# A change to a kernel

A Trainium2 kernel in Tile for eight cores. Each change is traced through the code before it is run; then its result is given, and at the end why.

## The inputs

From the reference program:

~~~python
kernel_name = 'mk_metaformer_d1_conv_nchw1024_r2_adc235'
~~~

The reference program's inputs, by name, type and shape, before any split over the cores:

~~~text
x: bfloat16 [4, 512, 24, 24]
L0_conv_global_token: bfloat16 [1, 1, 128]
L0_conv_in_proj_w: bfloat16 [512, 128]
L0_conv_conv_w: bfloat16 [256, 4]
L0_conv_conv_b: bfloat16 [256]
L0_conv_x_proj_w: bfloat16 [40, 256]
L0_conv_dt_proj_w: bfloat16 [256, 8]
L0_conv_dt_proj_b: bfloat16 [256]
L0_conv_A_log: bfloat16 [256, 16]
L0_conv_D: bfloat16 [256]
L0_conv_out_proj_w: bfloat16 [128, 256]
L0_ffn_memory_tokens: bfloat16 [256, 128, 512]
L0_ffn_memory_router: bfloat16 [512, 256]
~~~

## The kernel

This version passes the check below.

~~~python
import numpy as np
import concourse.bass as bass
from concourse import mybir
DT = mybir.dt
ACT = mybir.ActivationFunctionType
OP = mybir.AluOpType
F32, BF, F16, U32, I32 = DT.float32, DT.bfloat16, DT.float16, DT.uint32, DT.int32
UNITS = [384, 480, 480, 480, 480]
CHUNKS = [(0, 0, 384), (1, 0, 480), (2, 0, 480), (3, 0, 480), (4, 0, 288), (4, 288, 192)]
NST = 16
HW = 576
LOOK = 10
DVE_HC = set(range(92, 96))
LAG = 5
def input_shard_spec():
    batch = ("core_a", "core_b")
    return {
        "x": (batch, None, None, None),
        "L0_conv_dt_proj_w": ("hbm", None),
        "L0_conv_dt_proj_b": ("hbm",),
        "L0_conv_A_log": ("hbm", None),
        "L0_conv_D": ("hbm",),
        "L0_conv_out_proj_w": (None, "hbm"),
    }
def kernel(tc, ins, outs):
    nc = tc.nc
    x = ins["x"]
    out = outs[0]
    NU, NCH = len(UNITS), len(CHUNKS)
    ut0 = [sum(UNITS[:i]) for i in range(NU)]
    uhw0 = [t // 4 for t in ut0]
    unhw = [t // 4 for t in UNITS]
    cL = [c[2] for c in CHUNKS]
    nhw = [c // 4 for c in cL]
    hw0 = [sum(nhw[:i]) for i in range(NCH)]
    n8 = [n // 8 for n in nhw]
    groups = [list(range(8))]
    from contextlib import ExitStack
    es = ExitStack()
    with es:
        def sb(name, bufs=1):
            return es.enter_context(tc.tile_pool(name=name, bufs=bufs))
        cst = sb("cst")
        wk2 = sb("wk2", 2)
        wk3 = sb("wk3", 3)
        wk4 = sb("wk4", 4)
        wdA = sb("wdA", LOOK + 2)
        whc = sb("whc", LAG + 3)
        ps = es.enter_context(tc.tile_pool(name="ps", bufs=1, space=bass.MemoryType.PSUM))
        psd = es.enter_context(tc.tile_pool(name="psd", bufs=3, space=bass.MemoryType.PSUM))
        def misc(shape, name):
            return ps.tile(shape, F32, name=name, tag="misc", bufs=4)
        def py_tile(shape):
            return ps.tile(shape, F32, name="py", tag="py", bufs=1)
        rcv0 = cst.tile([128, 8, 4], F32, name="rcv0")
        snd1 = [cst.tile([128, 8, 4 * n8[i]], BF, name=f"snd1_{i}") for i in range(NCH)]
        rcv1 = [cst.tile([128, 8, 4 * n8[i]], BF, name=f"rcv1_{i}") for i in range(NCH)]
        res = [cst.tile([128, 16, nhw[i]], BF, name=f"res_{i}") for i in range(NCH)]
        snd2 = [cst.tile([128, 16, n8[i]], BF, name=f"snd2_{i}") for i in range(NCH)]
        rcv3 = cst.tile([128, 8, 256], BF, name="rcv3")
        cdram = [nc.dram_tensor(f"c_scr{i}", [NST, UNITS[i]], BF) for i in range(NU)]
        shared = [rcv0[:], rcv3[:]] + [t[:] for t in rcv1] + [t[:] for t in res]
        cc = es.enter_context(tc.collective(replica_groups=groups, shared_outs=shared, sems=2 + 2 * NCH))
        s_e0, s_e3 = cc.sems[0], cc.sems[1]
        s_e1 = cc.sems[2:2 + NCH]
        s_e2 = cc.sems[2 + NCH:2 + 2 * NCH]
        es.enter_context(tc.manual_schedule())
        xv = x[0].rearrange("(c r) h w -> c r (h w)", r=4)
        xt = cst.tile([128, 4, HW], BF, name="xt")
        alog = cst.tile([128, NST], BF, name="alog")
        nc.scalar.dma_start(out=alog[:], in_=ins["L0_conv_A_log"][:, :])
        nc.sync.dma_start(out=xt[:, :, 0:unhw[0]], in_=xv[:, :, 0:unhw[0]])
        w_all = cst.tile([128, 4, 128], BF, name="w_all")
        nc.sync.dma_start(out=w_all[:], in_=ins["L0_conv_in_proj_w"][:, :].rearrange("(b e) d -> e b d", b=4))
        cw_all = cst.tile([128, 2, 4], BF, name="cw_all")
        nc.sync.dma_start(out=cw_all[:], in_=ins["L0_conv_conv_w"][:, :].rearrange("(b e) k -> e b k", b=2))
        cb_all = cst.tile([128, 2, 1], BF, name="cb_all")
        nc.sync.dma_start(out=cb_all[:], in_=ins["L0_conv_conv_b"][:].rearrange("(b e o) -> e b o", b=2, o=1))
        tok = cst.tile([128, 1], BF, name="tok")
        nc.sync.dma_start(out=tok[:], in_=ins["L0_conv_global_token"][0].rearrange("o d -> d o"))
        xw_all = cst.tile([40, 2, 128], BF, name="xw_all")
        nc.sync.dma_start(out=xw_all[:], in_=ins["L0_conv_x_proj_w"][:, :].rearrange("j (b e) -> j b e", b=2))
        dtw = cst.tile([128, 8], BF, name="dtw")
        nc.sync.dma_start(out=dtw[:], in_=ins["L0_conv_dt_proj_w"][:, :])
        dtb = cst.tile([128, 1], BF, name="dtb")
        nc.sync.dma_start(out=dtb[:], in_=ins["L0_conv_dt_proj_b"][:].unsqueeze(1))
        nc.sync.dma_start(out=xt[:, :, unhw[0]:HW], in_=xv[:, :, unhw[0]:HW])
        dD = cst.tile([128, 1], BF, name="dD")
        nc.sync.dma_start(out=dD[:], in_=ins["L0_conv_D"][:].unsqueeze(1))
        wo = cst.tile([128, 128], BF, name="wo")
        nc.sync.dma_start(out=wo[:], in_=ins["L0_conv_out_proj_w"][:, :])
        mk = np.ones((8, 128, 2), np.float32)
        for s in range(8):
            for ci in range(2):
                for j in range(n8[ci]):
                    if 1 <= hw0[ci] + s * n8[ci] + j <= 128:
                        mk[s, [b * n8[ci] + j for b in range(4)], ci] = 0.0
        rtr = cst.tile([128, 4, 256], BF, name="rtr")
        nc.sync.dma_start(out=rtr[:], in_=ins["L0_ffn_memory_router"][:, :].rearrange("(c r) m -> c r m", r=4))
        pid = nc.sync.partition_id()
        r64 = nc.sync.snap((pid % 2) * 64)
        lnmask = cst.tile([128, 2], F32, name="lnmask")
        nc.sync.dma_start(out=lnmask[:], in_=nc.inline_tensor(mk, "k_mk")[bass.ds(pid, 1)].rearrange("o k c -> (o k) c"))
        ident = cst.tile([128, 128], BF, name="ident")
        nc.gpsimd.memset(ident[:], 1.0)
        nc.gpsimd.affine_select(
            out=ident[:], in_=ident[:], pattern=[[-1, 128]], compare_op=OP.is_equal, fill=0.0, base=0, channel_multiplier=1
        )
        cM1 = cst.tile([128, 128], F16, name="cM1")
        nc.vector.memset(cM1[:], -1.0 / 512)
        cM1w = cst.tile([128, 512], F16, name="cM1w")
        nc.vector.memset(cM1w[:], 0.0)
        ones512 = cst.tile([128, 1], BF, name="ones512")
        nc.vector.memset(ones512[:], 1.0 / 512)
        vpid = nc.vector.partition_id()
        vhalf = nc.vector.snap(vpid % 2)
        vother = nc.vector.snap((vpid + 1) % 2)
        vbatch = nc.vector.snap(vpid // 2)
        xn = cst.tile([128, 4 + 2304], F16, name="xn")
        nc.vector.memset(xn[:, 0:3], 0.0)
        hst = cst.tile([128, NST, 480], BF, name="hst")
        uT = [cst.tile([128, 2, 514], F16, name=f"u{k}") for k in range(3)]
        dtuT = [cst.tile([128, 514], BF, name=f"dtu{k}") for k in range(2)]
        pads = [cst.tile([128, 4, 4, 128], BF, name=f"pad{k}") for k in range(2)]
        nc.gpsimd.memset(pads[0][:], 0.0)
        for t_ in uT:
            nc.gpsimd.memset(t_[:, :, 480:514], 0.0)
        for t_ in dtuT:
            nc.gpsimd.memset(t_[:, 480:514], 0.0)
        cM0 = cst.tile([128, 128], F16, name="cM0")
        nc.vector.tensor_scalar(out=cM0[:], in0=ident[:], scalar1=-1.0 / 512, scalar2=None, op0=OP.add)
        id16 = cst.tile([128, 128], F32, name="id16")
        nc.vector.tensor_scalar(out=id16[:], in0=ident[:], scalar1=1.0 / 16, scalar2=None, op0=OP.mult)
        halfid = cst.tile([128, 128], BF, name="halfid")
        nc.vector.tensor_scalar(out=halfid[:], in0=ident[:], scalar1=0.5, scalar2=None, op0=OP.mult)
        mask64 = cst.tile([128, 64], BF, name="mask64")
        nc.vector.tensor_tensor(mask64[:], ident[:, 0:64], ident[:, 64:128], op=OP.add)
        m32 = cst.tile([128, 32], BF, name="m32")
        nc.vector.tensor_tensor(m32[:], mask64[:, 0:32], mask64[:, 32:64], op=OP.add)
        mask32 = cst.tile([128, 32, 16], BF, name="mask32")
        nc.vector.tensor_copy(mask32[:], m32[:].unsqueeze(2).to_broadcast([128, 32, 16]))
        nc.gpsimd.memset(pads[1][:], 0.0)
        onesf = cst.tile([128, 128], F32, name="onesf")
        nc.gpsimd.memset(onesf[:], 1.0 / 512)
        one1 = cst.tile([1, 64], F32, name="one1")
        nc.gpsimd.memset(one1[:], 1.0)
        warm = cst.tile([128, 1], F32, name="warm")
        nc.scalar.activation(warm[:], ones512[:], ACT.Exp)
        ex0 = cst.tile([128, NST], F32, name="ex0")
        nc.scalar.activation(ex0[:], alog[:], ACT.Exp)
        nc.scalar.activation(warm[:], ones512[:], ACT.Silu)
        def spin(k):
            pw = misc([128, 512], "spin")
            for _ in range(k):
                nc.tensor.matmul(pw[:], cM1[:], cM1w[:], start=True, stop=True)
        st = {}
        epsT = cst.tile([128, 2], F32, name="epsT")
        nc.gpsimd.memset(epsT[:, 0:1], 1e-6)
        nc.gpsimd.memset(epsT[:, 1:2], 1e-5)
        def rsqrt16_pool(v, c, n, nm):
            a = wk3.tile([n, 1], F32, name=f"a_{nm}")
            y = wk3.tile([n, 3], F32, name=f"y_{nm}")
            b = wk3.tile([n, 2], F32, name=f"b_{nm}")
            nc.scalar.activation(a[:], v, ACT.Identity, bias=epsT[0:n, c:c + 1])
            yield 2
            nc.gpsimd.tensor_scalar(
                out=y[:, 0:1].bitcast(I32), in0=a[:].bitcast(I32), scalar1=-0.5, scalar2=float(0x5F3759DF), op0=OP.mult, op1=OP.add
            )
            yield 1
            for k, c_ in ((0, 3.0), (1, 12.0)):
                nc.gpsimd.tensor_scalar(out=b[:, k:k + 1], in0=y[:, k:k + 1], scalar1=y[:, k:k + 1], scalar2=a[:], op0=OP.mult, op1=OP.mult)
                yield 1
                nc.gpsimd.tensor_scalar(
                    out=y[:, k + 1:k + 2], in0=b[:, k:k + 1], scalar1=c_, scalar2=y[:, k:k + 1], op0=OP.subtract, op1=OP.mult
                )
                yield 1 + k
            return y[:, 2:3]
        def rsqrt16(v, eps, n, nm):
            a = wk3.tile([n, 1], F32, name=f"a_{nm}")
            y = wk3.tile([n, 3], F32, name=f"y_{nm}")
            b = wk3.tile([n, 2], F32, name=f"b_{nm}")
            nc.vector.tensor_scalar(out=a[:], in0=v, scalar1=eps, scalar2=None, op0=OP.add)
            yield 1
            nc.vector.tensor_scalar(
                out=y[:, 0:1].bitcast(I32), in0=a[:].bitcast(I32), scalar1=-0.5, scalar2=float(0x5F3759DF), op0=OP.mult, op1=OP.add
            )
            for k, c in ((0, 3.0), (1, 12.0)):
                yield 1
                nc.vector.scalar_tensor_tensor(out=b[:, k:k + 1], in0=y[:, k:k + 1], scalar=a[:], in1=y[:, k:k + 1], op0=OP.mult, op1=OP.mult)
                yield 1
                nc.vector.scalar_tensor_tensor(out=y[:, k + 1:k + 2], in0=b[:, k:k + 1], scalar=c, in1=y[:, k:k + 1], op0=OP.subtract, op1=OP.mult)
            return y[:, 2:3]
        def ln_in(j):
            n, h0_ = unhw[j], uhw0[j]
            pc = misc([128, 4, n], "pc")
            for r in range(4):
                for q in range(4):
                    nc.tensor.matmul(pc[:, r, :], (cM0 if q == r else cM1)[:], xt[:, q, h0_:h0_ + n], start=(q == 0), stop=(q == 3))
            yield 1
            sq = wk2.tile([128, 4, n], BF, name="sq")
            nc.scalar.activation(sq[:], pc[:], ACT.Square)
            yield 1
            pv = misc([128, 1 + n], "pv")
            for r in range(4):
                nc.tensor.matmul(pv[0:n, 0:1], sq[:, r, :], ones512[:], start=(r == 0), stop=(r == 3))
            yield 1 if j > 1 else 2
            if j < 2:
                y = yield from rsqrt16(pv[0:n, 0:1], 1e-6, n, "in")
                yield 1
            else:
                y = yield from rsqrt16_pool(pv[0:n, 0:1], 0, n, "in")
            nc.tensor.matmul(pv[:, 1:1 + n], y.to_broadcast([n, 128]), id16[0:n, 0:n], start=True, stop=True)
            yield 1
            rsb = wk2.tile([128, n], F32, name="rsb")
            nc.scalar.activation(rsb[:], pv[:, 1:1 + n], ACT.Copy)
            yield 2
            xo = xn[:, 4 + ut0[j]:4 + ut0[j] + UNITS[j]].rearrange("p (h q w s) -> p q s h w", q=2, w=24, s=2)
            pcv = pc[:].rearrange("p (q s) (h w) -> p q s h w", q=2, w=24)
            rsv = rsb[:].rearrange("p (h w) -> p h w", w=24)
            for q in range(2):
                for s in range(2):
                    nc.vector.tensor_tensor(xo[:, q, s], pcv[:, q, s], rsv, op=OP.mult)
        def in_proj(j):
            L = UNITS[j]
            o = 1 if j == 0 else 0
            lo = 0 if j == 0 else ut0[j] + 1
            Lc = L + o
            u = uT[j % 3]
            st[j] = dict(u=u, o=o, Lc=Lc)
            for b in range(2):
                pu = misc([128, Lc], "pu")
                for k in range(4):
                    nc.tensor.matmul(pu[:], wk[:, b, k, :], xn[:, lo + k:lo + k + Lc], start=(k == 0), stop=(k == 3))
                yield 1
                nc.scalar.activation(u[:, b, 0:Lc], pu[:], ACT.Silu, bias=cbf[:, b:b + 1])
        def z_of(j):
            L = UNITS[j]
            pz = misc([128, L], "pz")
            nc.tensor.matmul(pz[:], wzT[:], xn[:, 4 + ut0[j]:4 + ut0[j] + L], start=True, stop=True)
            yield 1
            g = wk3.tile([128, L], BF, name="g")
            nc.scalar.activation(g[:], pz[:], ACT.Silu)
            st[j]["g"] = g
        def dt_of(j):
            u, Lc = st[j]["u"], st[j]["Lc"]
            pd = misc([128, Lc], "pd")
            for b in range(2):
                nc.tensor.matmul(pd[:], wdt[:, b, :], u[:, b, 0:Lc], start=(b == 0), stop=(b == 1))
            yield 1
            dtt = wk4.tile([128, Lc], F32, name="dtt")
            nc.scalar.activation(dtt[:], pd[:], ACT.Softplus, bias=dtbf[:])
            st[j]["dt"] = dtt
        def c_of(j, eng):
            L, u, o = UNITS[j], st[j]["u"], st[j]["o"]
            pC = misc([16, L], "pC")
            for b in range(2):
                nc.tensor.matmul(pC[:], xwT[:, b, 24:40], u[:, b, o:o + L], start=(b == 0), stop=(b == 1))
            yield 1
            cs_ = wk2.tile([16, L], BF, name="c_sb")
            if eng is nc.vector:
                eng.tensor_copy(cs_[:], pC[:])
            else:
                eng.activation(cs_[:], pC[:], ACT.Copy)
            nc.sync.dma_start(out=cdram[j][:, :], in_=cs_[:])
            crep = wk2.tile([128, NST, L], BF, name="crep")
            for k in range(4):
                nc.sync.dma_start(
                    out=crep[:, 4 * k:4 * k + 4, :].rearrange("p n t -> p (n t)"),
                    in_=cdram[j][4 * k:4 * k + 4, :].rearrange("n t -> (n t)").unsqueeze(0).to_broadcast([128, 4 * L]),
                )
            st[j]["crep"] = crep
        def b_of(j, eng):
            L, u, o = UNITS[j], st[j]["u"], st[j]["o"]
            nb = (L + 127) // 128
            pB = misc([128, nb, 16], "pB")
            for k in range(nb):
                cs = slice(o + 128 * k, o + 128 * k + 128)
                for b in range(2):
                    nc.tensor.matmul(pB[:, k, :], u[:, b, cs], xwT[:, b, 8:24], start=(b == 0), stop=(b == 1))
            yield 1
            bT = wk2.tile([128, nb, 16], BF, name="bT")
            if eng is nc.vector:
                eng.tensor_copy(bT[:], pB[:])
            else:
                eng.activation(bT[:], pB[:], ACT.Copy)
            yield 2
            Bd = wk2.tile([128, nb, 32, 16], BF, name="Bd")
            st[j]["Bd"] = Bd
            for k in range(0, nb, 2):
                kk = min(2, nb - k)
                nc.vector.tensor_tensor(
                    Bd[:, k:k + kk],
                    mask32[:].unsqueeze(1).to_broadcast([128, kk, 32, 16]),
                    bT[:, k:k + kk, :].unsqueeze(2).to_broadcast([128, kk, 32, 16]),
                    op=OP.mult,
                )
                yield 1
        def dtu_of(j, eng):
            L, u, o, Lc, dtt = UNITS[j], st[j]["u"], st[j]["o"], st[j]["Lc"], st[j]["dt"]
            nb = (L + 127) // 128
            dtu = dtuT[j % 2]
            eng.tensor_tensor(dtu[:, 0:Lc], dtt[:], u[:, 0, 0:Lc], op=OP.mult)
            yield 2
            pad = pads[j % 2]
            halves = (nc.vector, nc.scalar) if j == 0 else (nc.scalar,)
            pTs = []
            for e_ in halves:
                pT = misc([128, nb, 128], "pT")
                for k in range(nb):
                    nc.tensor.matmul(pT[:, k, :], dtu[:, o + 128 * k:o + 128 * k + 128], ident[:], start=True, stop=True)
                pTs.append(pT)
            yield 1
            for a in range(4):
                rows = slice(32 * a, 32 * a + 32)
                e_, pT = halves[a % len(halves)], pTs[a % len(halves)]
                if e_ is nc.scalar:
                    nc.scalar.activation(pad[rows, 0:nb, a, :], pT[rows], ACT.Copy)
                else:
                    e_.tensor_copy(pad[rows, 0:nb, a, :], pT[rows])
            st[j]["pad"] = pad
        dAs, pbs, hcs = {}, {}, {}
        def decay(g):
            i, n = divmod(g, NST)
            j, off, L = CHUNKS[i]
            o = st[j]["o"] + off
            dA = wdA.tile([128, L], F32, name="dA")
            nc.scalar.activation(dA[:], st[j]["dt"][:, o:o + L], ACT.Exp, scale=Aneg[:, n:n + 1])
            dAs[g] = dA
        def inject(g):
            i, n = divmod(g, NST)
            j, off, L = CHUNKS[i]
            pb = psd.tile([128, L], F32, name="pb")
            pad, Bd = st[j]["pad"], st[j]["Bd"]
            for q in range(L // 32):
                k, a = divmod(q + off // 32, 4)
                nc.tensor.matmul(pb[:, 32 * q:32 * q + 32], pad[:, k, a, :], Bd[:, k, :, n], start=True, stop=True)
            pbs[g] = pb
        def scan(g):
            i, n = divmod(g, NST)
            j, off, L = CHUNKS[i]
            h = hst[:, n, 0:L]
            nc.vector.tensor_tensor_scan(h, dAs.pop(g)[:], pbs.pop(g)[:], st["h"][n], op0=OP.mult, op1=OP.add)
            st["h"][n] = hst[:, n, L - 1:L]
            hc = whc.tile([128, L], BF, name="hc")
            eng = nc.vector if g in DVE_HC else nc.gpsimd
            eng.tensor_tensor(hc[:], h, st[j]["crep"][:, n, off:off + L], op=OP.mult)
            hcs[g] = hc
        def readout(g):
            i, n = divmod(g, NST)
            j, off, L = CHUNKS[i]
            if n == 0:
                st["py", i] = py_tile([128, L])
                o = st[j]["o"] + off
                nc.tensor.matmul(st["py", i][:], diagD[:], st[j]["u"][:, 0, o:o + L], start=True, stop=False)
            nc.tensor.matmul(st["py", i][:], ident[:], hcs.pop(g)[:], start=False, stop=(n == NST - 1))
        def finish_chunk(i):
            j, off, L = CHUNKS[i]
            n = nhw[i]
            yg = wk2.tile([128, L], BF, name="yg")
            nc.vector.tensor_tensor(yg[:], st["py", i][:], st[j]["g"][:, off:off + L], op=OP.mult)
            yield 1
            po = misc([128, 4, n], "po")
            ygv = yg[:].rearrange("p (h q w s) -> p q s h w", q=2, w=24, s=2)
            for r in range(4):
                nc.tensor.matmul(po[:, r, :], woT[:], ygv[:, r // 2, r % 2], start=True, stop=False)
                nc.tensor.matmul(po[:, r, :], halfid[:], xt[:, r, hw0[i]:hw0[i] + n], start=False, stop=True)
            yield 1
            pov = po[:].rearrange("p r (s j) -> p s r j", s=8)
            nc.scalar.activation(snd1[i][:].rearrange("p s (r j) -> p s r j", r=4), pov, ACT.Copy)
            yield 1
            inc = cc.remote_dma_broadcast_einops(rcv1[i][:], snd1[i][:], remote_sem=s_e1[i], rearrange="R p S f -> S p R f")
            if i == 0:
                e0 = cst.tile([128, 4], F32, name="e0")
                nc.vector.tensor_copy(e0[:], po[:, :, 0])
                yield 1
                inc0 = cc.remote_dma_broadcast_einops(rcv0[:], e0[:], remote_sem=s_e0, repeat="R p f -> S p R f")
            if i == NCH - 2:
                yield 3
            yield 3
            cc.wait_inc(s_e1[i], inc, acquire=[rcv1[i][:]])
            if i == 0:
                cc.wait_inc(s_e0, inc0, acquire=[rcv0[:]])
            m = n8[i]
            k = 4 * m
            last = i == NCH - 1
            rv = rcv1[i][:].rearrange("p (b e) f -> p b e f", e=2)
            if last:
                t = wk2.tile([128, 4, k], BF, name="t2")
                nc.vector.tensor_tensor(t[:], rv[:, :, 0], rv[:, :, 1], op=OP.add)
            def centered():
                pc = misc([128, 4, 4, m], "pc2")
                for r in range(4):
                    for q in range(4):
                        for e in range(2):
                            nc.tensor.matmul(
                                pc[:, r], (cM0 if q == r else cM1)[:], rv[:, :, e, q * m:(q + 1) * m],
                                start=(q == 0 and e == 0), stop=(q == 3 and e == 1),
                            )
                return pc[:].rearrange("p r b j -> p r (b j)")
            pc = centered()
            yield 1
            sq = wk2.tile([128, 4, k], BF, name="sq2")
            nc.scalar.activation(sq[:], pc, ACT.Square)
            yield 1
            pv = misc([128, 1 + k], "pv2")
            for r in range(4):
                nc.tensor.matmul(pv[0:k, 0:1], sq[:, r], ones512[:], start=(r == 0), stop=(r == 3))
            yield 1
            if last:
                y = yield from rsqrt16(pv[0:k, 0:1], 1e-5, k, "out")
            else:
                y = yield from rsqrt16_pool(pv[0:k, 0:1], 1, k, "out")
            if i < 2:
                ym = wk2.tile([k, 1], F32, name="ym")
                nc.gpsimd.tensor_tensor(ym[:], y, lnmask[0:k, i:i + 1], op=OP.mult)
                y = ym[:]
                yield 1
            if not last:
                pc = centered()
            nc.tensor.matmul(pv[:, 1:1 + k], y.to_broadcast([k, 128]), id16[0:k, 0:k], start=True, stop=True)
            yield 1
            rs = wk2.tile([128, k], F32, name="rsb2")
            nc.scalar.activation(rs[:], pv[:, 1:1 + k], ACT.Copy)
            yield 2
            ln = wk2.tile([128, 4, 4, m], BF, name="ln2")
            nc.vector.tensor_tensor(
                ln[:].rearrange("p r b j -> p r (b j)"),
                pc,
                rs[:].unsqueeze(1).to_broadcast([128, 4, k]),
                op=OP.mult,
            )
            yield 1
            lnv = ln[:].rearrange("p r b j -> p b r j")
            if last:
                tv = t[:].rearrange("p b (r j) -> p b r j", r=4)
                nc.vector.tensor_tensor(snd2[i][:].rearrange("p (b r) j -> p b r j", r=4), lnv, tv, op=OP.add)
            else:
                pS = misc([128, 4, 4 * m], "pS")
                nc.tensor.matmul(pS[:], ident[:], rv[:, :, 0], start=True, stop=False)
                nc.tensor.matmul(pS[:], ident[:], rv[:, :, 1], start=False, stop=False)
                nc.tensor.matmul(pS[:].rearrange("p b (r j) -> p b r j", r=4), ident[:], lnv, start=False, stop=True)
                yield 1
                nc.scalar.activation(snd2[i][:].rearrange("p (b r) j -> p b (r j)", r=4), pS[:], ACT.Copy)
                yield 1
            inc = 0
            for q in range(2):
                a = slice(8 * q, 8 * q + 8)
                inc += cc.remote_dma_broadcast_einops(
                    res[i][:, a, :].rearrange("p a (s j) -> p a s j", s=8), snd2[i][:, a, :], remote_sem=s_e2[i],
                    repeat="R p a j -> S p a R j",
                )
            yield 4
            cc.wait_inc(s_e2[i], inc, acquire=[res[i][:]])
            if i >= 2:
                yield from store(i)
        ov = out.rearrange("b (c r) h w -> c b r (h w)", r=4)
        def store_one(i, b):
            (nc.scalar if i == NCH - 1 and b % 2 else nc.sync).dma_start(
                out=ov[:, b, :, hw0[i]:hw0[i] + nhw[i]], in_=res[i][:, 4 * b:4 * b + 4, :]
            )
        def store(i):
            for b in range(4):
                store_one(i, b)
            yield 0
        def router():
            own = rcv0[:].rearrange("p (b e) r -> p b e r", e=2)[:, bass.ds(vbatch, 1)]
            t0 = cst.tile([128, 4], F32, name="t0")
            nc.vector.tensor_tensor(t0[:], own[:, 0, 0], own[:, 0, 1], op=OP.add)
            yield 1
            pm = misc([128, 4], "pm")
            nc.tensor.matmul(pm[:, 0:4], onesf[:], t0[:], start=True, stop=True)
            yield 4
            mean = cst.tile([128, 1], F32, name="mean")
            nc.vector.reduce_sum(mean[:], pm[:], axis=mybir.AxisListType.X)
            yield 1
            xc = cst.tile([128, 4], F32, name="xc0")
            nc.vector.tensor_scalar(out=xc[:], in0=t0[:], scalar1=mean[:], scalar2=None, op0=OP.subtract)
            yield 1
            sq = cst.tile([128, 4], F32, name="sq0")
            nc.vector.tensor_tensor(sq[:], xc[:], xc[:], op=OP.mult)
            yield 1
            pv = misc([128, 4], "pv0")
            nc.tensor.matmul(pv[:], onesf[:], sq[:], start=True, stop=True)
            yield 4
            var = cst.tile([128, 1], F32, name="var0")
            nc.vector.reduce_sum(var[:], pv[:], axis=mybir.AxisListType.X)
            yield 1
            rstd = yield from rsqrt16_pool(var[:], 1, 128, "r")
            yield 6
            x0 = cst.tile([128, 4], F32, name="x0")
            nc.vector.tensor_scalar(out=x0[:], in0=xc[:], scalar1=rstd, scalar2=1.0 / 16, op0=OP.mult, op1=OP.mult)
            yield 1
            xh = cst.tile([128, 4], BF, name="xh")
            nc.vector.tensor_copy(xh[:], x0[:])
            yield 1
            xl = cst.tile([128, 4], BF, name="xl")
            nc.vector.tensor_tensor(xl[:], x0[:], xh[:], op=OP.subtract)
            yield 1
            psc = misc([1, 256], "psc")
            k = 0
            for v in (xh, xl):
                for r in range(4):
                    nc.tensor.matmul(psc[:], v[:, r:r + 1], rtr[:, r, :], start=(k == 0), stop=(k == 7))
                    k += 1
            yield 4
            sc = cst.tile([1, 256], F32, name="sc")
            nc.vector.tensor_copy(sc[:], psc[:])
            yield 1
            top = cst.tile([1, 8], F32, name="top")
            idx = cst.tile([1, 8], U32, name="idx")
            nc.vector.max(top[:], sc[:])
            yield 1
            nc.vector.max_index(idx[:], top[:], sc[:])
            yield 1
            mem = cst.tile([128, 4, 512], BF, name="mem")
            mt = ins["L0_ffn_memory_tokens"]
            for k in range(8):
                v = nc.sync.value_load(idx[0:1, k:k + 1], min_val=0, max_val=255)
                nc.sync.dma_start(
                    out=mem[64 * (k % 2):64 * (k % 2) + 64, k // 2, :],
                    in_=mt[bass.ds(v, 1), bass.ds(r64, 64), :].rearrange("o t d -> (o t) d"),
                )
            st["mem"] = mem
            nm = cst.tile([1, 1], F32, name="nm")
            nc.vector.tensor_scalar(out=nm[:], in0=top[:, 0:1], scalar1=-1.0, scalar2=None, op0=OP.mult)
            yield 1
            ex = cst.tile([1, 8], F32, name="ex")
            nc.scalar.activation(ex[:], top[:], ACT.Exp, bias=nm[:])
            yield 2
            sm = cst.tile([1, 1], F32, name="sm")
            nc.vector.reduce_sum(sm[:], ex[:], axis=mybir.AxisListType.X)
            yield 1
            rc = cst.tile([1, 1], F32, name="rc")
            nc.vector.reciprocal(rc[:], sm[:])
            yield 1
            wts = cst.tile([1, 2, 4], F32, name="wts")
            nc.vector.tensor_scalar(
                out=wts[:].rearrange("p e k -> p k e"), in0=ex[:].rearrange("p (k e) -> p k e", e=2), scalar1=rc[:], scalar2=None, op0=OP.mult
            )
            yield 1
            pw = misc([128, 4], "pwt")
            nc.tensor.matmul(pw[0:64, :], one1[:], wts[:, 0, :], start=True, stop=True)
            nc.tensor.matmul(pw[64:128, :], one1[:], wts[:, 1, :], start=True, stop=True)
            yield 4
            wcol = cst.tile([128, 4], F32, name="wcol")
            nc.vector.tensor_copy(wcol[:], pw[:])
            yield 1
            st["wcol"] = wcol
        def combine():
            mem, wcol = st["mem"], st["wcol"]
            wd = cst.tile([128, 4, 64], BF, name="wd")
            for k in range(4):
                nc.vector.tensor_scalar(out=wd[:, k, :], in0=mask64, scalar1=wcol[:, k:k + 1], scalar2=None, op0=OP.mult)
            yield 1
            pm = misc([128, 4, 64], "pmem")
            for r in range(4):
                for k in range(4):
                    nc.tensor.matmul(
                        pm[:, r, :], mem[:, k, :].rearrange("p (c r) -> p r c", r=4)[:, r], wd[:, k, :], start=(k == 0), stop=(k == 3)
                    )
            cm = cst.tile([128, 256], BF, name="cm")
            nc.scalar.activation(cm[:], pm[:].rearrange("p r t -> p (r t)"), ACT.Copy)
            yield 1
            inc = cc.remote_dma_broadcast_einops(rcv3[:], cm[:], remote_sem=s_e3, repeat="R p f -> S p R f")
            yield 6
            cc.wait_inc(s_e3, inc, acquire=[rcv3[:]])
            yield 1
            for i in range(2):
                yield from add_memory(i)
        def add_memory(i):
            lo, hi = max(1, hw0[i]), min(129, hw0[i] + nhw[i])
            for b in range(4):
                dst = res[i][:, 4 * b:4 * b + 4, lo - hw0[i]:hi - hw0[i]]
                pM = misc([128, 4, hi - lo], "pM")
                for e in range(2):
                    a, z = max(lo, 1 + 64 * e), min(hi, 65 + 64 * e)
                    if a >= z:
                        continue
                    src = rcv3[:, 2 * b + e, :].rearrange("p (r t) -> p r t", r=4)[:, :, a - 1 - 64 * e:z - 1 - 64 * e]
                    nc.tensor.matmul(pM[:, :, a - lo:z - lo], ident[:], dst[:, :, a - lo:z - lo], start=True, stop=False)
                    nc.tensor.matmul(pM[:, :, a - lo:z - lo], ident[:], src, start=False, stop=True)
                yield 1
                nc.scalar.activation(dst, pM[:], ACT.Copy)
                store_one(i, b)
                yield 1
        def run(gen):
            for _ in gen:
                pass
        def step(gen, k=1):
            for _ in range(k):
                next(gen, None)
        spin(5)
        ln0 = ln_in(0)
        step(ln0, 2)
        spin(1)
        step(ln0)
        cwf = cst.tile([128, 2, 4], F32, name="cwf")
        wp = cst.tile([128, 2, 128], BF, name="wp")
        cbf = cst.tile([128, 2], F32, name="cbf")
        xwp = cst.tile([40, 2, 128], BF, name="xwp")
        wz = cst.tile([128, 128], BF, name="wz")
        order = ((0, vhalf), (1, vother))
        for s, v in order:
            nc.vector.tensor_copy(cwf[:, s:s + 1, :], cw_all[:, bass.ds(v, 1), :])
        diag = cst.tile([128, 2, 4, 128], BF, name="diag")
        def cdiag(s, k):
            nc.vector.tensor_scalar(out=diag[:, s, k, :], in0=ident[:], scalar1=cwf[:, s, k:k + 1], scalar2=None, op0=OP.mult)
        nc.vector.tensor_copy(wp[:, 0:1, :], w_all[:, bass.ds(vhalf, 1), :])
        for k in range(4):
            cdiag(0, k)
        wk = cst.tile([128, 2, 4, 128], F16, name="wk")
        def fold(s):
            pw = misc([128, 512], "pw")
            nc.tensor.matmul(pw[:], wp[:, s, :], diag[:, s].rearrange("p k e -> p (k e)"), start=True, stop=True)
            nc.scalar.activation(wk[:, s].rearrange("p k e -> p (k e)"), pw[:], ACT.Copy)
        fold(0)
        spin(2)
        nc.vector.tensor_copy(wp[:, 1:2, :], w_all[:, bass.ds(vother, 1), :])
        step(ln0)
        cdiag(1, 0)
        step(ln0)
        cdiag(1, 1)
        step(ln0)
        cdiag(1, 2)
        step(ln0)
        cdiag(1, 3)
        step(ln0)
        fold(1)
        for s, v in order:
            nc.vector.tensor_copy(cbf[:, s:s + 1].unsqueeze(2), cb_all[:, bass.ds(v, 1), :])
        step(ln0, 2)
        nc.vector.tensor_copy(xn[:, 3:4], tok[:])
        for s, v in order:
            nc.vector.tensor_copy(xwp[:, s:s + 1, :], xw_all[:, bass.ds(v, 1), :])
        px = misc([128, 512], "px")
        for s in range(2):
            nc.tensor.matmul(px[:, 40 * s:40 * s + 40], xwp[:, s, :], ident[0:40, 0:40], start=True, stop=True)
        nc.tensor.matmul(px[0:8, 128:256], dtw[:], ident[:], start=True, stop=True)
        spin(2)
        run(ln0)
        proj = in_proj(0)
        step(proj)
        xwT = cst.tile([128, 2, 40], BF, name="xwT")
        nc.vector.tensor_copy(xwT[:], px[:, 0:80].rearrange("p (a b) -> p a b", a=2))
        dtwT = cst.tile([8, 128], BF, name="dtwT")
        nc.vector.tensor_copy(dtwT[:], px[0:8, 128:256])
        pdw = misc([128, 512], "pdw")
        for s in range(2):
            nc.tensor.matmul(pdw[:, 128 * s:128 * s + 128], xwp[0:8, s, :], dtwT[:], start=True, stop=True)
        step(proj)
        wdt = cst.tile([128, 2, 128], F16, name="wdt")
        nc.vector.tensor_copy(wdt[:], pdw[:, 0:256].rearrange("p (a b) -> p a b", a=2))
        dtbf = cst.tile([128, 1], F32, name="dtbf")
        nc.vector.tensor_copy(dtbf[:], dtb[:])
        Aneg = cst.tile([128, NST], F32, name="Aneg")
        nc.vector.tensor_scalar(out=Aneg[:], in0=ex0[:], scalar1=-1.0, scalar2=None, op0=OP.mult)
        run(proj)
        nc.scalar.activation(warm[:], ones512[:], ACT.Softplus)
        run(dt_of(0))
        run(c_of(0, nc.vector))
        bgen = b_of(0, nc.vector)
        step(bgen, 2)
        pg = misc([128, 16], "pg")
        for b in range(2):
            nc.tensor.matmul(
                pg[:], st[0]["u"][:, b, 0:1].to_broadcast([128, 128]), xwT[:, b, 8:24], start=(b == 0), stop=(b == 1)
            )
        nc.scalar.activation(warm[:], ones512[:], ACT.Exp)
        ln1 = ln_in(1)
        step(ln1)
        dgen = dtu_of(0, nc.vector)
        step(dgen, 2)
        run(bgen)
        run(dgen)
        step(ln1)
        decay(0)
        step(ln1)
        dg = cst.tile([128, 1], F32, name="dg")
        nc.vector.tensor_copy(dg[:], dtuT[0][:, 0:1])
        h0 = cst.tile([128, 16], F32, name="h0")
        nc.vector.tensor_scalar(out=h0[:], in0=pg[:], scalar1=dg[:], scalar2=None, op0=OP.mult)
        st["h"] = [h0[:, n:n + 1] for n in range(NST)]
        Df = cst.tile([128, 1], F32, name="Df")
        diagD = cst.tile([128, 128], BF, name="diagD")
        wzT = cst.tile([128, 128], BF, name="wzT")
        woT = cst.tile([128, 128], BF, name="woT")
        def late_weights():
            nc.vector.tensor_copy(Df[:], dD[:])
            nc.vector.tensor_copy(wz[:].unsqueeze(1), w_all[:, bass.ds(vhalf + 2, 1), :])
            yield 1
            nc.vector.tensor_scalar(out=diagD[:], in0=ident[:], scalar1=Df[:], scalar2=None, op0=OP.mult)
            pt = misc([128, 512], "pt")
            nc.tensor.matmul(pt[:, 0:128], wz[:], ident[:], start=True, stop=True)
            nc.tensor.matmul(pt[:, 128:256], wo[:], ident[:], start=True, stop=True)
            yield 1
            nc.scalar.activation(wzT[:], pt[:, 0:128], ACT.Copy)
            nc.scalar.activation(woT[:], pt[:, 128:256], ACT.Copy)
        total = NST * NCH
        due = []
        def fast(gen, k):
            i = 0
            for d in gen:
                i += d
                if i >= k:
                    yield i // k
                    i %= k
        def at(g, gen):
            due.append([g, gen])
        def unit(j):
            st["hold"] = True
            yield from in_proj(j)
            if j == 1:
                yield from z_of(0)
            yield from z_of(j)
            yield from dt_of(j)
            st["hold"] = False
            at(g, b_of(j, nc.scalar))
            at(g, c_of(j, nc.scalar))
            at(g + 1, dtu_of(j, nc.gpsimd if j > 1 else nc.vector))
        at(0, late_weights())
        at(1, fast(ln1, 3))
        at(5, unit(1))
        for j in range(2, NU):
            b = NST * (j - 2)
            at(b - 2 if j > 2 else 2, ln_in(j))
            at(b + 17, unit(j))
        at(30, fast(router(), 3))
        at(54, combine())
        for i in range(NCH):
            at(NST * (i + 1) + LAG + 1, finish_chunk(i))
        nxt = 1
        def emit_decays(k):
            nonlocal nxt
            while k and nxt < total and nxt <= g + LOOK and not st.get("hold") and "dt" in st.get(CHUNKS[nxt // NST][0], {}):
                decay(nxt)
                nxt += 1
                k -= 1
        g = 0
        emit_decays(2)
        inject(0)
        inject(1)
        while g < total + LAG or due:
            for d in list(due):
                while d[0] <= g:
                    k = next(d[1], None)
                    if k is None:
                        due.remove(d)
                        break
                    d[0] += k
            emit_decays(2)
            if g + 2 < total:
                inject(g + 2)
            if g < total:
                scan(g)
            if 0 <= g - LAG < total:
                readout(g - LAG)
            g += 1
~~~

## The check

Each version is built for the chip and then run in the instruction-level simulator with its race detector on. The run must end, and the outputs must be finite and agree with the reference within bounds. A version can fail by a data race, a semaphore race, a deadlock, NaN or inf, wrong values, a read of memory that it has not written, or a refusal by the build. The simulator fills memory that was never written with NaN and refuses most reads of bytes that still belong to an earlier tile. Tile gives a tile its slot at its first write; tiles of one tag take their slots in the order in which the code first writes them, while other ready work may be reordered; a deadlock over slots is found when the kernel is built.

## Change 1, to the kernel above

~~~diff
--- before.py
+++ after.py
@@ -11,7 +11,7 @@
 HW = 576
 LOOK = 10
 DVE_HC = set(range(92, 96))
-LAG = 5
+LAG = 3
 def input_shard_spec():
     batch = ("core_a", "core_b")
     return {
@@ -199,6 +199,10 @@
             yield 1
             sq = wk2.tile([128, 4, n], BF, name="sq")
             nc.scalar.activation(sq[:], pc[:], ACT.Square)
+            if j > 1:
+                pcs = wk2.tile([128, 4, n], F16, name="pcs")
+                nc.scalar.activation(pcs[:], pc[:], ACT.Copy)
+                pc = pcs
             yield 1
             pv = misc([128, 1 + n], "pv")
             for r in range(4):
@@ -227,12 +231,22 @@
             Lc = L + o
             u = uT[j % 3]
             st[j] = dict(u=u, o=o, Lc=Lc)
+            pus = []
             for b in range(2):
                 pu = misc([128, Lc], "pu")
                 for k in range(4):
                     nc.tensor.matmul(pu[:], wk[:, b, k, :], xn[:, lo + k:lo + k + Lc], start=(k == 0), stop=(k == 3))
-                yield 1
+                    if k == 1 and j > 1:
+                        yield 1
+                pus.append(pu)
+                yield 1
+                if j > 1:
+                    continue
                 nc.scalar.activation(u[:, b, 0:Lc], pu[:], ACT.Silu, bias=cbf[:, b:b + 1])
+            if j > 1:
+                st["hold"] = True
+                for b, pu in enumerate(pus):
+                    nc.scalar.activation(u[:, b, 0:Lc], pu[:], ACT.Silu, bias=cbf[:, b:b + 1])
         def z_of(j):
             L = UNITS[j]
             pz = misc([128, L], "pz")
@@ -371,7 +385,7 @@
             inc = cc.remote_dma_broadcast_einops(rcv1[i][:], snd1[i][:], remote_sem=s_e1[i], rearrange="R p S f -> S p R f")
             if i == 0:
                 e0 = cst.tile([128, 4], F32, name="e0")
-                nc.vector.tensor_copy(e0[:], po[:, :, 0])
+                nc.scalar.activation(e0[:], po[:, :, 0], ACT.Copy)
                 yield 1
                 inc0 = cc.remote_dma_broadcast_einops(rcv0[:], e0[:], remote_sem=s_e0, repeat="R p f -> S p R f")
             if i == NCH - 2:
@@ -415,7 +429,7 @@
                 nc.gpsimd.tensor_tensor(ym[:], y, lnmask[0:k, i:i + 1], op=OP.mult)
                 y = ym[:]
                 yield 1
-            if not last:
+            if i < 2:
                 pc = centered()
             nc.tensor.matmul(pv[:, 1:1 + k], y.to_broadcast([k, 128]), id16[0:k, 0:k], start=True, stop=True)
             yield 1
@@ -496,13 +510,14 @@
             xl = cst.tile([128, 4], BF, name="xl")
             nc.vector.tensor_tensor(xl[:], x0[:], xh[:], op=OP.subtract)
             yield 1
+            yield 3
             psc = misc([1, 256], "psc")
             k = 0
             for v in (xh, xl):
                 for r in range(4):
                     nc.tensor.matmul(psc[:], v[:, r:r + 1], rtr[:, r, :], start=(k == 0), stop=(k == 7))
                     k += 1
-            yield 4
+            yield 7
             sc = cst.tile([1, 256], F32, name="sc")
             nc.vector.tensor_copy(sc[:], psc[:])
             yield 1
@@ -707,7 +722,7 @@
         def at(g, gen):
             due.append([g, gen])
         def unit(j):
-            st["hold"] = True
+            st["hold"] = j == 1
             yield from in_proj(j)
             if j == 1:
                 yield from z_of(0)
@@ -715,15 +730,15 @@
             yield from dt_of(j)
             st["hold"] = False
             at(g, b_of(j, nc.scalar))
-            at(g, c_of(j, nc.scalar))
-            at(g + 1, dtu_of(j, nc.gpsimd if j > 1 else nc.vector))
+            at(g + (j > 1), c_of(j, nc.scalar))
+            at(g + 1 + (j > 1), dtu_of(j, nc.gpsimd if j > 1 else nc.vector))
         at(0, late_weights())
         at(1, fast(ln1, 3))
         at(5, unit(1))
         for j in range(2, NU):
             b = NST * (j - 2)
-            at(b - 2 if j > 2 else 2, ln_in(j))
-            at(b + 17, unit(j))
+            at(b - 2 if j > 2 else 1, ln_in(j))
+            at(b + 16, unit(j))
         at(30, fast(router(), 3))
         at(54, combine())
         for i in range(NCH):
@@ -747,7 +762,7 @@
                         due.remove(d)
                         break
                     d[0] += k
-            emit_decays(2)
+            emit_decays(2 if nxt - g < 6 else 1)
             if g + 2 < total:
                 inject(g + 2)
             if g < total:
~~~

### Trace

1. The hunks in order.
- `LAG = 3`: shrinks `whc` from 8 to 6 slots, moves `readout` and every `finish_chunk` start two loops earlier.
- `ln_in`, j>1: ACT copies `pc` to an SBUF F16 tile `pcs` (`wk2`), and `pc` is rebound.
- `in_proj`, j>1: both `pu` tiles (`misc`) are built with yields between halves, and both Silus come at the end with `hold` set.
- `e0`: DVE copy becomes an ACT Copy of `po`.
- `centered()` is repeated only for i<2, so `pc2` of i=2..4 lives until `ln`.
- `router`: `yield 3` added, `yield 4` becomes 7.
- `unit`: `hold` starts true only for j=1; `c_of`, `dtu_of` one loop later for j>1.
- `ln_in(2)` starts at 1, `unit(j)` at b+16.
- `emit_decays` takes 2 or 1 per loop.

2. LAG and `hc`. `scan(g)` writes hc(g) in loop g; `readout(g - LAG)` reads hc(g-3) there. hc(g+6) reuses its slot three loops after that read, so 6 slots suffice.

3. `py` has one slot. Chunk i's last readout is in loop 16(i+1)+2, the next `py` is first written in 16(i+1)+3, and `yg` reads the old one in 16(i+1)+4. Does PE, blocked at that write, block DVE? For i=0, PE stops at the end of loop 19. By then `inject(21)` is issued, and DVE reaches `yg` in loop 20 after scan(19) only. `g` of unit 0 exists since loop 8. For i=1 the same holds at loops 35 and 36: router and `finish_chunk(0)` then only use GpSimd. For i=2,3,4 (52, 68, 84) no DVE item before `yg` needs a later matmul. It closes.

4. `pcs`. Size 4·120·2 = 960 bytes, two slots 1920; `whc` lost two slots of 960. Space is unchanged. `nc.scalar.activation(pcs[:], pc[:], ACT.Copy)` reads PSUM and writes SBUF, legal for ScalarE by the PSUM page of the Trainium skill. The read `pcv = pc[:]...` now names `pcs`, written 13 loops before. Values are centred inputs of order one, and `xn` is F16 anyway; rounding is harmless.

5. `ln_in(j>1)` starting at s: `pc` s, ACT s+1, `pv` s+2, second `pv` matmul s+11, `rsb` s+12, `xo` s+14. For j=2,3,4, s = 1, 14, 30, so `xo` falls at 15, 28, 44. `unit(j)` starts at 16, 32, 48. Every `xn` column is written before `in_proj` reads it.

6. The early `ln_in(2)`: in loop 1 live `misc` tiles are ln1's `pc` and `pv`, `pt` and the new `pc`, exactly four. `pt` goes by ACT in loop 2, the new `pc` too. ln1 ends in loop 4. The new `pv` in loop 3 finds a slot.

7. `in_proj(j>1)` from s: pu0 at s and s+1, pu1 at s+2 and s+3, Silus at s+4, `pz` s+4, `pd` s+5, Softplus s+6. `u` has no earlier reader: `z_of` reads `xn`, `dt_of` follows the Silus. uT[0] for j=3 was last read by unit 0's work. Open groups sit in separate banks, so no `first_mm` crosses another group.

8. Can four `misc` tiles all wait for later PE work? The tight place is unit 3. `finish_chunk(0)`: start 20, wait 27, `pv2` 29, its second matmul 39. ln4's `pv`: 32 to 41. pu0 from 32, pu1 from 34. The router takes `pv0` in loop 32, because `fast` groups xc, sq and the matmul with `yield 4` into one trip of weight 6; its `reduce_sum` comes in loop 34.
Loop 32 thus holds pv2, pv, pu0, pv0: four. In loop 34 unit 3 stands before the router in `due`, so PE blocks at pu1 until DVE's `reduce_sum(var[:], pv[:]...)`. DVE needs only scans up to 33, whose injects were issued by loop 31, and the finished `pv0`. It frees. The suspicion of a cycle closes here, with no spare slot.

9. Onward from loop 34: pv2, pv, pu0, pu1 are held; the router's next PSUM tile, `psc`, is in loop 41. No allocation comes before `pz` in loop 36, after both Silus in code. ACT needs only finished matmuls for them. Loop 37: `pd` follows the ACT read of `pz`; `po` of chunk 1 then makes pv2, pv, pd, po. Loop 39: second `pc2`, then `pB`, then `pC`, which waits for ACT's `bT` copy issued before it. Loops 41 to 43: `psc`, `pc2` of chunk 1, `pT`, with the old `pc2` freed by `ln` in 42. All proceed.

10. The longer-lived `pc2`. For i=2: wait 58, `pc2` 58 to 72, `pv2` 60 to 70. Beside them come `pM` from 63 (read one loop later by ACT), `po` in 69 and `pT` in 58. At most four, and the transient ones are freed by ACT independently. i=3 holds 74 to 88, i=4 93 to 107. Chunk 5 waits at 106, adding its `pc2` and later `pv2`; of chunk 4's tiles only `pc2` is still held then, until 107. The contents are the same sums as the second `centered()` gave.

11. Unit 4: pu0 48, pu1 50, with `pv2` of chunk 1 (44 to 55) and `po` in 53. At most four. Unit 2: pu0 16, pu1 18, ln3's `pv`; `pz` 20 makes four, and `pd`, `po` in 21 come after the Silus and the `pz` read.

12. Router dictionary entries. Its yields sum to 54, 18 loops at three each, so `st["wcol"]` is set in loop 48. `combine` reads it at 54. `rcv0` is waited for in loop 27 and `router` starts at 30. `e0` in loop 23 is an ACT read of `po`, before its send in 24.

13. Decays. With the new rate `nxt` is 3 before loop 0, then 5, 7, 9, 10, 11 after loops 0 to 4. `hold` covers loops 5 to 9, needing dA(9); dA(10) is already emitted. Loop 10 emits two more. Later the lead is about 7 and holds last two loops (20-21, 36-37, 52-53). `dAs.pop(g)` always finds its entry. Twelve `wdA` slots cover `LOOK`.

14. Late `dtu_of`, `c_of`. j=2: `dtu_of` at 24, pad at 27, first needed by `inject(32)` in loop 30. j=3: 40 to 43, needed 46. j=4: 56 to 59, needed 62. `crep` is requested at 23, 39, 55 and read at 32, 48, 64. pads[0] for j=2 was last read in loop 13, pads[1] for j=3 in loop 29.

15. Memory tail: `add_memory(0)` runs from 63, after res[0]'s wait at 49; `add_memory(1)` from 71, after res[1]'s at 64. The semaphore waits and increments keep their pairing.

16. No fault was found. The riskiest access is pu1's first write in loop 34 with all four `misc` slots taken; the router's `reduce_sum(var[:], pv[:]...)` in the same loop frees one without needing blocked PE work. The forecast is a pass, with residual risk in slot deadlock.

Verdict before the run: it passes the check (chance of passing: 83 in 100).

### Result

The version passed the check.

## Why change 1 passed

A near version deadlocked:

~~~text
concourse.bass_interp.DeadlockException: Deadlock detected!
Tile pv0_1441 (needed by I-1442, InstMatmult from kernel.py::493) is waiting for a slot of tag 'misc' of pool 'ps' (bufs=4); all of that tag's slots are held by pc_1356, pu_1429, pv2_1329, pv_1432.
If the tiles on a line above must be live at the same time, raise bufs= for their tag or give some of them another tag.
Core 0, ins I-1447, InstMatmult from kernel.py::346 deadlocked waiting for instruction I-1442, InstMatmult from kernel.py::493 to start in instruction I-1447
Core 0, ins I-1448, InstMatmult from kernel.py::346 deadlocked waiting for instruction I-1447, InstMatmult from kernel.py::346 to start in instruction I-1448
[cut]
~~~

From that version to this one:

~~~diff
--- before.py
+++ after.py
@@ -200,4 +200,8 @@
             sq = wk2.tile([128, 4, n], BF, name="sq")
             nc.scalar.activation(sq[:], pc[:], ACT.Square)
+            if j > 1:
+                pcs = wk2.tile([128, 4, n], F16, name="pcs")
+                nc.scalar.activation(pcs[:], pc[:], ACT.Copy)
+                pc = pcs
             yield 1
             pv = misc([128, 1 + n], "pv")
~~~

The rule comes from the code and the message: tag `misc` has `bufs=4`, and under `tc.manual_schedule()` PE takes its matmuls in the order written, so a tile's first matmul must not wait for a slot that only a later matmul can free.

The place that decides is loop 32. `pv2` (chunk 0, from 29), `pu` (unit 3), `pv` (`ln_in(4)`) and then the router's `pv0` are live, exactly four. `ln_in(4)`'s `pc` from loop 30 would be a fifth. The lines `nc.scalar.activation(pcs[:], pc[:], ACT.Copy)` and `pc = pcs` end its last PSUM read in loop 31, so the loop-44 multiply reads SBUF.

The near version lacks only those lines, and its message names the same set: `pv0_1441` waits while `pc_1356`, `pu_1429`, `pv2_1329` and `pv_1432` hold the slots. Each holder needs a later matmul: `pv2` and `pv` their second ones (39, 41), `pu` the rest of unit 3 before the Silus, `pc` the `rsb` that follows `pv`. I-1447, likely in `inject`, queues behind I-1442.

The first kernel also kept `pc` until the multiply. By count, unit 3 started at 33 there, so loop 32 held `pc`, `pv2`, `pv`, `pv0`; the next tile waited only for the router's DVE read.

On a chip. No chip run of this version is shown, and a pass in the simulator leaves that open.

The trace in hindsight. The forecast was right. Step 8 decided it: its loop-32 census of `pv2`, `pv`, `pu0`, `pv0` names the waiting tile and three of the four holders in the near version's message. The fourth, `pc`, is the one that the copy in step 4 retires; step 16 credits the router's `reduce_sum` rather than that copy.

Step 14 is false at "`crep` is requested at 23, 39, 55": `c_of` writes `pC` in those loops and yields 1, so the DMAs follow at 24, 40 and 56, still before the reads at 32, 48 and 64.

The pass settles the residual slot-deadlock doubt of step 16 for this schedule.

To carry over. When a change lengthens the life of PSUM tiles in one tag, count the tag's live tiles loop by loop, including every other generator's, and, where `tc.manual_schedule()` fixes PE's order, check that no first matmul waits for a slot freed only by a later matmul. A copy to SBUF that ends a long-lived tile's last PSUM read can be what keeps that count within `bufs`.
